# A change to a kernel

A Trainium2 kernel in raw Bass for eight cores. Each change is traced through the code before it is run; then its result is given, and at the end why.

## The inputs

From the reference program:

~~~python
kernel_name = 'mk_seq_postln_d1_jaxref_r8_99d7b2'
~~~

The reference program's inputs, by name, type and shape, before any split over the cores:

~~~text
L0_attn_x: float32 [32, 256, 128]
L0_attn_qkv_w: float32 [384, 128]
L0_attn_qkv_b: float32 [384]
L0_attn_proj_w: float32 [128, 128]
L0_attn_proj_b: float32 [128]
L0_ffn_ln1_w: float32 [128]
L0_ffn_c_attn_w: float32 [128, 384]
L0_ffn_c_proj_w: float32 [128, 128]
L0_ffn_ln2_w: float32 [128]
L0_ffn_router_w: float32 [128, 8]
L0_ffn_w1: float32 [128, 2048]
L0_ffn_w2: float32 [2048, 128]
~~~

## The kernel

This version passes the check below. Parts that the changes do not touch are left out, as marked.

~~~python
import numpy as np
import concourse.bass as bass
from concourse import mybir
from contextlib import ExitStack
CORES = 8
C = 128
SEQ, T = 32, 256
H, HD = 16, 8
E, F = 8, 256
P = 128
UNITS = SEQ // CORES
TILES = T // P
QUADS, J = 4, 4
PAIRS, SLOT = 2, 16
PARTS = 3
GROUP = 32
LANES = 4
DATA = GROUP - 1
CHUNKS = QUADS * 2
BANK = 512
NF = E * F // P
CONSTS = 2 + 2
HALF = H // 2
UPS = 4
MSCALE = 64.0
W2_SCALE = 64.0
MASKED = 60000.0
DIAG = 1024.0
EPS = 1e-5
SCALE = HD ** -0.5
BANKS = 8
PT_SLOTS = 6
WARM_PRODUCTS = 13
LAST_TILE = ("M", "down", UNITS - 1, TILES - 1)
LAST_ORDER = ([TILES - 1], range(TILES - 1))
ORDER = """
W split 0 | W busy 0 | A pack 0 | A in 0 | W load 0 | W busy 1 | W split 1 | A qk 0 0 | W busy 2 | A in 1 | A qk 0 1
A qk 1 0 | A qk 1 1 | W bias 0 | W split 2 | A in 2 | A v 0 | A in 3 | W load 1 | A max 0 0 | A max 0 1 | A max 0 2
A split 0 | W busy 3 | A max 0 3 | A qk 2 0 | A pack 1 | A qk 2 1 | W busy 4 | A mt 0 0 | A max 0 4 | W busy 5
A max 0 5 | W vals 0 | A v 1 | A exp 0 0 | A max 0 6 | W busy 6 | A max 0 7 | W load 2 | A v 2 | A exp 0 1
A max 1 0 | A mt 0 1 | A exp 0 2 | A max 1 1 | A qk 3 0 | A exp 0 3 | W load 3 | A max 1 2 | A qk 3 1 | A exp 0 4
A exp 0 5 | A pv 0 0 | A pack 2 | A max 1 3 | A exp 0 6 | A max 1 4 | A pv 0 1 | A max 1 5 | A exp 0 7 | A max 1 6
W vals 1 | A mt 1 0 | A pv 0 2 | A max 1 7 | A pv 0 3 | W vals 2 | A split 1 | A max 2 0 | A exp 1 0 | A exp 1 1
A mt 1 1 | A pack 3 | A ut 0 | A split 2 | A exp 1 2 | A max 2 1 | A ot 0 | A max 2 2 | W vals 3 | A xpb 0 | A xpb 1
A v 3 | A split 3 | A max 2 3 | A exp 1 3 | A proj 0 | A pv 1 0 | A exp 1 4 | A exp 1 5 | W load 4 | A max 2 4
A pv 1 1 | A mt 2 0 | A max 2 5 | A exp 1 6 | A exp 1 7 | A max 2 6 | A z 0 | A max 2 7 | A pv 1 2 | A exp 2 0
A max 3 0 | B in 0 | A pv 1 3 | A max 3 1 | A exp 2 1 | W load 5 | A mt 2 1 | A exp 2 2 | B pack 0 | A ut 1
A exp 2 3 | A max 3 2 | A max 3 3 | A ot 1 | B qk 0 | A proj 1 | A exp 2 4 | A pv 2 0 | A mt 3 0 | A exp 2 5
A max 3 4 | A exp 2 6 | W load 6 | A pv 2 1 | A max 3 5 | A max 3 6 | W load 7 | A exp 2 7 | A pv 2 2 | A max 3 7
A pv 2 3 | A exp 3 0 | A z 1 | B max 0 0 | A mt 3 1 | A exp 3 1 | A ut 2 | B max 0 1 | B in 1 | A ot 2 | A exp 3 2
B max 0 2 | B max 0 3 | B qk 1 | A exp 3 3 | A exp 3 4 | A xpb 2 | A xpb 3 | A pv 3 0 | B max 0 4 | A exp 3 5
A proj 2 | A exp 3 6 | A pv 3 1 | B max 0 5 | A exp 3 7 | B max 0 6 | B pack 1 | A pv 3 2 | A z 2 | A pv 3 3
B mt 0 0 | W load 8 | B max 0 7 | B max 1 0 | A ut 3 | W split 3 | W busy 7 | B mt 0 1 | B exp 0 0 | A ot 3 | B in 2
B v 0 | B exp 0 1 | A proj 3 | B exp 0 2 | B exp 0 3 | B max 1 1 | B qk 2 | B exp 0 4 | B pv 0 0 | B max 1 2
B exp 0 5 | B max 1 3 | B v 1 | A z 3 | B pv 0 1 | B max 1 4 | B in 3 | B exp 0 6 | B max 1 5 | B exp 0 7 | W load 9
B max 1 6 | B pack 2 | B max 1 7 | B v 2 | B qk 3 | B mt 1 0 | B max 2 0 | B max 2 1 | B pv 0 2 | W split 4
B max 2 2 | B pack 3 | B pv 0 3 | B mt 1 1 | B exp 1 0 | B max 2 3 | B ut 0 | B exp 1 1 | B v 3 | B max 2 4
B exp 1 2 | B mt 2 0 | B max 2 5 | B ot 0 | B exp 1 3 | B max 2 6 | B exp 1 4 | B max 2 7 | B exp 1 5 | B proj 0
B pv 1 0 | B exp 1 6 | B exp 1 7 | B max 3 0 | B pv 1 1 | B mt 2 1 | B exp 2 0 | B max 3 1 | B z 0 | B exp 2 1
B pv 1 2 | B max 3 2 | B exp 2 2 | B max 3 3 | B pv 1 3 | B exp 2 3 | B max 3 4 | B exp 2 4 | B max 3 5 | B ut 1
B mt 3 0 | M in 0 | B exp 2 5 | B pv 2 0 | B max 3 6 | B exp 2 6 | B exp 2 7 | B pv 2 1 | B max 3 7 | M rank 0
B exp 3 0 | M logits 0 | B exp 3 1 | B pv 2 2 | B mt 3 1 | B pv 2 3 | B ot 1 | B exp 3 2 | B exp 3 3 | B ut 2
B proj 1 | B ot 2 | M route 0 | B z 1 | B exp 3 4 | B exp 3 5 | B pv 3 0 | B exp 3 6 | B exp 3 7 | B proj 2
M up 0 0 | M in 1 | B pv 3 1 | B pv 3 2 | B z 2 | M up 0 1 | B pv 3 3 | M logits 1 | M up 0 2 | B ut 3 | M rank 1
M in 2 | M up 0 3 | B ot 3 | M up 1 0 | B proj 3 | M up 1 1 | M rank 2 | M logits 2 | B z 3 | M up 1 2 | M down 0 0
M down 0 1 | M in 3 | M up 1 3 | M up 2 0 | M rank 3 | M route 1 | M up 2 1 | M logits 3 | M up 2 2 | M down 1 0
M up 2 3 | M down 1 1 | M up 3 0 | M route 2 | M up 3 1 | M up 3 2 | M route 3 | M up 3 3 | M down 2 0 | M down 2 1
M out 0 | M out 1 | M down 3 0 | M down 3 1 | M end 0 | M out 2 | M end 1 | M rest 3 | M end 2 | M out 3 | M end 3
"""
def order_of(text):
    steps = [x.split() for x in text.replace("\n", "|").split("|") if x.strip()]
    return [tuple(int(w) if w.isdigit() else w for w in x) for x in steps]
D_STEPS = {("A", "in"), ("B", "in"), ("M", "in"), ("A", "qk"), ("B", "qk"), ("A", "max"), ("B", "max"), ("A", "ut"),
           ("B", "ut"), ("A", "proj"), ("B", "proj"), ("M", "down"), ("M", "rest"), ("W", "bias")}
A_STEPS = {(s, k) for s in "AB" for k in ("v", "mt", "exp", "pv", "ot")} | {("M", "logits"), ("M", "up")}
P_STEPS = {("W", "busy")}
BUSY_PRODUCTS = 6
def banks_of(step):
    return 2 if step[1] in ("max", "exp", "up", "down") and step != LAST_TILE else 1
def opens(step):
    return step[1] == "pv" and step[3] % 2 == 0
def places(steps):
    d_at, a_at, pt_at, last, first_bank, before = {}, {}, {}, {}, {}, {}
    user = [None] * BANKS
    used = [0] * BANKS
    open_banks = set()
    when = {x: n for n, x in enumerate(steps)}
    for x in steps:
        assert last.get(x[:2], ()) < x[2:], x
        last[x[:2]] = x[2:]
        if x[:2] in D_STEPS:
            d_at[x] = len(d_at)
        if x[:2] in A_STEPS and not opens(x):
            a_at[x] = len(a_at)
        if x[1] == "exp":
            pt_at[x] = len(pt_at)
        if x in first_bank:
            open_banks.remove(first_bank[x])
            used[first_bank[x]] = when[x] + 1
        elif x[:2] in D_STEPS | A_STEPS | P_STEPS:
            n = banks_of(x)
            b = min((b for b in range(0, BANKS, n) if not open_banks & set(range(b, b + n))), key=lambda b: max(used[b:b + n]))
            olds = {y for y in user[b:b + n] if y}
            before[x] = [max(ys, key=at.get) for at in (d_at, a_at) if (ys := [y for y in olds if y in at])]
            first_bank[x] = b
            reader = None if x[:2] in P_STEPS else x
            if opens(x):
                reader = (*x[:3], x[3] + 1)
                first_bank[reader], before[reader] = b, []
                open_banks.add(b)
            user[b:b + n], used[b:b + n] = [reader] * n, [when[x] + 1] * n
    exps = list(pt_at)
    for old, new in zip(exps, exps[PT_SLOTS:]):
        assert when[old[0], "pv", old[2], old[3] // 2] < when[new], (old, new)
    assert when["W", "split", 2] < when[exps[PT_SLOTS - 1]]
    for u in range(2, UNITS):
        assert when["M", "down", u - 2, TILES - 1] < when["M", "up", u, 0]
    return d_at, a_at, pt_at, first_bank, before
def program(nc, x, w_a, b_cols, bv_col, proj_a, pb_row, ln1, w_b, proj_b, ln2, router, w1, w2,
            rope, mask, tie, out):
    f32, f16, b16 = mybir.dt.float32, mybir.dt.float16, mybir.dt.bfloat16
    ALU, ACT, AX = mybir.AluOpType, mybir.ActivationFunctionType, mybir.AxisListType
    steps = order_of(ORDER)
    d_at, a_at, pt_at, first_bank, before = places(steps)
# ... lines 125 to 128 left out
    with ctx:
        def sb(name, shape, dt=f32):
            return ctx.enter_context(nc.sbuf_tensor(name, shape, dt))
        def each(name, shape, dt=f32, n=UNITS):
            return [sb(f"{name}{i}", shape, dt) for i in range(n)]
        def sem(name):
            return ctx.enter_context(nc.semaphore(name))
        def each_sem(name):
            return [sem(f"{name}{u}") for u in range(UNITS)]
# ... lines 138 to 142 left out
        projs = {"A": sb("proj_as", [P, C]), "B": sb("proj_bs", [P, C])}
# ... lines 144 to 147 left out
        ones = sb("ones", [1, P])
        bias = sb("bias", [P, C])
        halfc = sb("halfc", [P, 2, TILES])
        lnw = {"B": sb("ln1s", [P, 1]), "M": sb("ln2s", [P, 1])}
# ... lines 152 to 160 left out
        rot = sb("rot", [P, 2, 2, T])
        qs = each("qs", [P, 2, 2, T], f16)
        qk = each("qk", [P, QUADS, 2, T], f16)
        v = each("v", [P, TILES, H, 32])
        mx = each("mx", [P, 3, H], b16)
# ... lines 166 to 199 left out
        psum = ctx.enter_context(nc.psum_tensor("psum", [P, BANKS * BANK], f32))
# ... lines 201 to 206 left out
        split_w = sem("split_w")
        high_w = sem("high_w")
        w2_scaled, w2_high, w2_split = sem("w2_scaled"), sem("w2_high"), sem("w2_split")
        pool_low, vector_low = sem("pool_low"), sem("vector_low")
        hi_done = {s: sem(f"hi_done_{s}") for s in "ABM"}
        qk_hi = sem("qk_hi")
        parted = [sem("parted_q"), sem("parted_k")]
        scaled = each_sem("scaled")
        packed = {s: each_sem(f"packed_{s}") for s in "AB"}
        mrows = {s: [each_sem(f"mrows_{s}{h}") for h in range(2)] for s in "AB"}
        mx_joined = sem("mx_joined")
        masked = sem("masked")
        xpb_done = sem("xpb_done")
        x1_done, x12_done = sem("x1_done"), sem("x12_done")
        bv_spread = sem("bv_spread")
        stats_done = {s: sem(f"stats_done_{s}") for s in "ABM"}
        rstd_done = {s: sem(f"rstd_done_{s}") for s in "ABM"}
        z_done = {s: sem(f"z_done_{s}") for s in "AB"}
        ranked, odds_done, gate_done = sem("ranked"), sem("odds_done"), sem("gate_done")
        summed = sem("summed")
        out_done = sem("out_done")
        stats_last, rstd_last, out_last = sem("stats_last"), sem("rstd_last"), sem("out_last")
        out_stored = sem("out_stored")
        dve_link, pool_link = sem("dve_link"), sem("pool_link")
        def cut(i, n, of):
            return slice(i * n // of, (i + 1) * n // of)
        def half_of(i, n):
            return cut(i, n, 2)
        W_PIECES = 4
        ACT_LOADS = (
            ("w_q", ((wa_f[:, 0:2], w_a[:, 0:2]),)),
            ("w_kv", ((wa_f[:, 2:5], w_a[:, 2:5]),)),
        )
        SP_LOADS = (
            ("rope", ((ropes[:, :, :], rope), (bcol[:, :], b_cols))),
            ("rows", ((bv[:, :], bv_col), (pb[:, :], pb_row), (projs["A"][:, :], proj_a))),
            ("w_b", ((wb_f, w_b), (lnw["B"][:, :], ln1), (projs["B"][:, :], proj_b))),
        )
        LATE_LOADS = (
            ("mask", ((masks[:, :], mask),)),
            ("w1", ((rt_f[:, :], router), (lnw["M"][:, :], ln2), (ties[:, :, :], tie))),
            *(("w1", tuple((w1_f[i][:, cut(n, E * F // 2, W_PIECES)], w1[:, cut(W_PIECES * i + n, E * F, 2 * W_PIECES)]) for n in (k, k + 1)))
              for i in range(2) for k in (0, 2)),
            *(("w2", tuple((w2_f[i][:, cut(n, NF // 2, W_PIECES)], w2[:, cut(W_PIECES * i + n, NF, 2 * W_PIECES)]) for n in (k, k + 1)))
              for i in range(2) for k in (0, 2)),
        )
        LOADS = ACT_LOADS + SP_LOADS + LATE_LOADS
        loads_of = {k: 16 * sum(len(pairs) for name, pairs in LOADS if name == k) for k, _ in LOADS}
        def banks(step):
            return psum[:, first_bank[step] * BANK:(first_bank[step] + banks_of(step)) * BANK]
        def d_done(*step):
            return d_at[step] + 1
        def a_done(*step):
            return a_at[step] + 1
        def low_made(*step):
            mine = step in vector_lows
            ups = [x for x in steps if x[:2] == step[:2] and (x in vector_lows) == mine]
            return vector_low if mine else pool_low, ups.index(step) + 1
        def max_chunk(c):
            return c // 4 * 2 + c % 4 // 2, c % 2
        block = ctx.enter_context(nc.Block())
        @block.sync
        def _(sp):
            sp.dma_start(xin[0][:, :, :], x_v[0]).then_inc(x_loaded[0], 16)
            for k, pairs in SP_LOADS[:1]:
                for dst, src in pairs:
                    sp.dma_start(dst, src).then_inc(loaded[k], 16)
            for u in range(1, UNITS):
                sp.dma_start(xin[u][:, :, :], x_v[u]).then_inc(x_loaded[u], 16)
            for k, pairs in SP_LOADS[1:]:
                for dst, src in pairs:
                    sp.dma_start(dst, src).then_inc(loaded[k], 16)
            for s, step, *args in steps:
                u = args[0]
                if step == "pack":
                    if s == "A":
                        sp.wait_ge(scaled[u], 2)
                        for w in range(2):
                            sp.wait_ge(parted[w], u + 1)
                    else:
                        sp.wait_ge(a_free, a_done("A", "exp", u, CHUNKS - 1))
                        sp.wait_ge(d_free, d_done("B", "qk", u))
                    flat = qs[u][:, :, :, :].rearrange("p w a n -> p (w a) n")
                    for part, halves in enumerate((slice(0, 4, 2), slice(1, 3), slice(0, 4, 3))):
                        sp.dma_start(qk[u][part:P:LANES, :, :, :].rearrange("p q w n -> p (q w) n"), flat[:, halves, :]).then_inc(packed[s][u], 16)
                if step == "load":
                    k, pairs = LATE_LOADS[u]
                    for dst, src in pairs:
                        sp.dma_start(dst, src).then_inc(loaded[k], 16)
                if step == "mt":
                    h = args[1]
                    sp.wait_ge(a_free, a_done(s, "mt", u, h))
                    sp.dma_start(qk[u][DATA:P:GROUP, 2 * h:2 * h + 2, 0, :], mt[u][:, h, :]).then_inc(mrows[s][h][u], 16)
                if step == "end" and u < UNITS - 1:
                    sp.wait_ge(out_done, u + 1)
                    sp.dma_start(out_v[u], z[u][:, :, :]).then_inc(out_stored, 16)
            for n, tiles in enumerate(LAST_ORDER):
                sp.wait_ge(out_last, n + 1)
                cut = slice(tiles[0], tiles[-1] + 1)
                sp.dma_start(out_v[UNITS - 1][:, cut, :], z[UNITS - 1][:, cut, :]).then_inc(out_stored, 16)
            sp.wait_ge(out_stored, 16 * (UNITS - 1 + len(LAST_ORDER)))
        @block.gpsimd
        def _(pool):
            links = [0]
            def link(instruction):
                links[0] += 1
                instruction.then_inc(pool_link, 1)
                pool.wait_ge(pool_link, links[0])
            pool.memset(ones[:, :], 1.0).then_inc(ones_set, 1)
            link(pool.memset(idf[:, :], 1.0))
            for sign in (1, -1):
                last = pool.affine_select(out=idf[:, :], in_=idf[:, :], pattern=[[sign, P]], compare_op=ALU.is_ge, fill=0.0,
                                          base=0, channel_multiplier=-sign)
                if sign == 1:
                    link(last)
            last.then_inc(ident_made, 1)
            pool.memset(halfc[:, :, :], -0.5).then_inc(consts, 1)
            pool.memset(ec[:, :, :], float(np.e)).then_inc(consts, 1)
            pool.wait_ge(ident_made, 1)
            for s, step, *args in steps:
                u = args[0]
                at = (s, step, *args)
                if step == "vals":
                    link(pool.memset(v[u][:, :, :, :], 0.0))
                    for n in range(2):
                        to = SLOT * n + HD
                        pool.memset(v[u][:, :, n::2, to:to + 1], 1.0).then_inc(v_ones, 1)
                    if u == 0:
                        pool.tensor_copy(idb[:, :], idf[:, :]).then_inc(consts, 1)
                        pool.tensor_scalar(big[:, :], idf[:, :], DIAG, 0.0, ALU.mult, ALU.add).then_inc(consts, 1)
                        pool.wait_ge(loaded["rows"], loads_of["rows"])
                        pool.tensor_copy(bv_wide[:, :], bv[:, 0:1].to_broadcast([C, P])).then_inc(bv_spread, 1)
                        pool.wait_ge(consts, CONSTS)
                if (s, step) == ("A", "split"):
                    for w in (1, 0):
                        if (u, w) == (0, 1):
                            continue
                        pool.wait_ge(d_free, d_done("A", "qk", u, w))
                        link(pool.tensor_tensor(qs[u][:, w, 0, :], rot[:, w, 0, :], rot[:, w, 1, :], ALU.add))
                        link(pool.tensor_tensor(rot[:, w, 0, :], rot[:, w, 0, :], rot[:, w, 1, :], ALU.add))
                        pool.tensor_tensor(qs[u][:, w, 1, :], rot[:, w, 0, :], qs[u][:, w, 0, :], ALU.subtract).then_inc(parted[w], 1)
                if at == ("W", "split", 4):
                    pool.wait_ge(loaded["w2"], loads_of["w2"])
                    for i in range(2):
                        pool.tensor_scalar(w2_f[i], w2_f[i], W2_SCALE, 0.0, ALU.mult, ALU.add).then_inc(w2_scaled, 1)
                    for i in range(2):
                        pool.wait_ge(w2_high, i + 1)
                        pool.tensor_tensor(w2s[:, 1, half_of(i, NF), :], w2_f[i], w2s[:, 0, half_of(i, NF), :], ALU.subtract).then_inc(w2_split, 1)
                if step == "up" and at not in vector_lows:
                    c = args[1]
                    pool.wait_ge(a_free, a_done(*at))
                    chunk = slice(UPS * c, UPS * (c + 1))
                    pool.tensor_tensor(hid[u % 2][:, 1, chunk, :], hid_f[c % 2][:, :, :], hid[u % 2][:, 0, chunk, :], ALU.subtract).then_inc(pool_low, 1)
                if (s, step) == ("A", "xpb"):
                    pool.wait_ge(d_free, max(d_done("A", "in", u), d_done("W", "bias", 0)))
                    pool.tensor_tensor(xin[u][:, :, :], xin[u][:, :, :], bias[:, :].unsqueeze(1).to_broadcast([P, TILES, C]), ALU.add).then_inc(xpb_done, 1)
                if (s, step) == ("B", "exp"):
                    c = args[1]
                    pool.wait_ge(a_free, a_done("B", "exp", u, c))
                    blocks = pt[pt_at["B", "exp", u, c] % PT_SLOTS][:, :, 0:2 * T].rearrange("p h (b n) -> p h b n", b=2)[:, :, :, 0:P]
                    pool.affine_select(out=blocks, in_=blocks, pattern=[[0, 2], [0, 2], [1, P]], compare_op=ALU.is_ge, fill=0.0,
                                       base=0, channel_multiplier=-1).then_inc(masked, 1)
                if step == "rest" or at == ("M", "out", UNITS - 1):
                    n = int(step == "out")
                    cut = slice(LAST_ORDER[n][0], LAST_ORDER[n][-1] + 1)
                    pool.wait_ge(stats_last, n + 1)
                    pool.tensor_tensor(rstd[u][:, 0, cut], ve[u][:, 0, cut], halfc[:, 0, cut], ALU.pow).then_inc(rstd_last, 1)
                if step == "proj" or (step == "out" and u < UNITS - 1):
                    pool.wait_ge(stats_done[s], u + 1)
                    n = 2 if s == "A" else 1
                    pool.tensor_tensor(rstd[u][:, 0:n, :], ve[u][:, 0:n, :], halfc[:, 0:n, :], ALU.pow).then_inc(rstd_done[s], 1)
                if (s, step) == ("A", "z"):
                    pool.wait_ge(rstd_done["A"], u + 1)
                    for i in range(TILES):
                        last = pool.tensor_scalar(x1[u][:, i, :], ya[u][:, i, :], mv[u][:, i, 0:1], rstd[u][:, 0, i:i + 1], ALU.subtract, ALU.mult)
                    last.then_inc(x1_done, 1)
                if (s, step) == ("B", "z"):
                    pool.wait_ge(x1_done, u + 1)
                    pool.tensor_tensor(x12[u][:, :, :], x2[u][:, :, :], x1[u][:, :, :], ALU.add).then_inc(x12_done, 1)
                    pool.wait_ge(x12_done, u + 1)
                if step == "rank":
                    pool.wait_ge(ranked, u + 1)
                    pool.tensor_tensor(odds[u][:, :, :], ec[:, :, :], fall[u][:, :, :], ALU.pow).then_inc(odds_done, 1)
                if step == "down" and at != LAST_TILE:
                    i = args[1]
                    n = TILES * u + i
                    pool.wait_ge(d_free, d_done("M", "down", u, i))
                    t = tmp[n % 2]
                    for half in (4, 2, 1):
                        link(pool.tensor_tensor(t[:, 0:half, :], t[:, 0:half, :], t[:, half:2 * half, :], ALU.add))
                    pool.tensor_tensor(acc[u][:, i, :], t[:, 0, :], x12[u][:, i, :], ALU.add).then_inc(summed, 1)
                    pool.wait_ge(summed, n + 1)
        @block.scalar
        def _(act):
            for k, pairs in ACT_LOADS:
                for dst, src in pairs:
                    act.dma_start(dst, src).then_inc(loaded[k], 16)
            for s, step, *args in steps:
                u = args[0]
                at = (s, step, *args)
                if at in a_at:
                    n = a_at[at]
                    ps = banks(at)
                    act.wait_ge(a_full, n + 1)
                if at in (("W", "split", 0), ("W", "split", 1)):
                    k, groups = ("w_q", slice(0, 2)) if u == 0 else ("w_kv", slice(2, 5))
                    act.wait_ge(loaded[k], loads_of[k])
                    act.activation(wa[:, 0, groups, :], wa_f[:, groups], ACT.Copy).then_inc(high_w, 1)
                if at == ("W", "split", 2):
                    act.wait_ge(loaded["w_b"], loads_of["w_b"])
                    act.activation(wb[:, 0, :, :], wb_f, ACT.Copy, scale=lnw["B"][:, 0:1]).then_inc(high_w, 1)
                if at == ("W", "split", 3):
                    act.wait_ge(loaded["w1"], loads_of["w1"])
                    act.activation(rts[:, 0, :], rt_f[:, :], ACT.Copy, scale=lnw["M"][:, 0:1])
                    for i in range(2):
                        last = act.activation(w1s[:, 0, half_of(i, E * F)], w1_f[i], ACT.Copy, scale=lnw["M"][:, 0:1])
                    last.then_inc(high_w, 1)
                if at == ("W", "split", 4):
                    act.wait_ge(w2_scaled, 2)
                    for i in range(2):
                        act.activation(w2s[:, 0, half_of(i, NF), :], w2_f[i], ACT.Copy).then_inc(w2_high, 1)
                if step == "in":
                    act.wait_ge(d_full, d_at[at] + 1)
                    act.activation(xs[u][:, 0, :], banks(at)[:, 0:T], ACT.Copy).then_inc(hi_done[s], 1)
                if (s, step) == ("B", "qk"):
                    act.wait_ge(d_full, d_at[at] + 1)
                    act.activation(qs[u][:, :, 0, :], banks(at)[:, 0:2 * T].rearrange("p (w n) -> p w n", w=2), ACT.Copy).then_inc(qk_hi, 1)
                if step == "v":
                    act.wait_ge(v_ones, 2 * (u + 1))
                    pairs = v[u][:, :, :, :].rearrange("p t (m s) r -> p (t m) (s r)", s=2)
                    for i in range(2):
                        to = i * (32 + SLOT)
                        last = act.activation(pairs[:, :, to:to + HD], ps[:, 0:T].rearrange("p (m s d) -> p m s d", s=2, d=HD)[:, :, i, :], ACT.Copy)
                    last.then_inc(a_free, 1)
                if step == "mt":
                    act.activation(mt[u][:, args[1], :], ps[0:HALF, 0:T], ACT.Copy, scale=-1.0 / MSCALE).then_inc(a_free, 1)
                if step == "exp":
                    if pt_at[at] == PT_SLOTS - 1:
                        act.wait_ge(split_w, 3)
                    n = T + (T if s == "A" else P)
                    src = ps[:, :].rearrange("p (h n) -> p h n", h=2)[:, :, 0:n]
                    act.activation(pt[pt_at[at] % PT_SLOTS][:, :, 0:n], src, ACT.Exp, scale=SCALE).then_inc(a_free, 1)
                if step == "pv" and not opens(at):
                    if u >= 1:
                        act.wait_ge(d_free, d_done(s, "ut", u - 1))
                    act.activation(ut[s][:, args[1] // 2, :], ps[:, 0:T], ACT.Copy).then_inc(a_free, 1)
                if step == "logits":
                    act.activation(lg[u][:, :, :], ps[:, 0:TILES * E].rearrange("p (t e) -> p t e", e=E), ACT.Copy).then_inc(a_free, 1)
                if step == "ot":
                    act.activation(ot[u][:, :], ps[:, 0:T], ACT.Copy).then_inc(a_free, 1)
                if step == "up":
                    c = args[1]
                    n = UPS * u + c
                    if n >= 2:
                        act.wait_ge(*low_made("M", "up", (n - 2) // UPS, (n - 2) % UPS))
                    src = ps[:, :].rearrange("p (c n) -> p c n", c=UPS)
                    act.activation(hid_f[n % 2][:, :, :], src, ACT.Gelu)
                    act.activation(hid[u % 2][:, 0, UPS * c:UPS * (c + 1), :], src, ACT.Gelu).then_inc(a_free, 1)
        @block.tensor
        def _(pe):
            def three(dst, wide, moving, start=True, stop=True):
                for n, (a, b) in enumerate(((0, 0), (1, 0), (0, 1))):
                    last = pe.matmul(dst, wide(a), moving(b), start=start and n == 0, stop=stop and n == 2)
                return last
            def turned(dst, src):
                for i in range(TILES):
                    last = pe.transpose(dst[:, i * P:(i + 1) * P], src[:, i, :], idf[:, :])
                return last
            for _ in range(WARM_PRODUCTS):
                pe.matmul(psum[:, 0:T], nc.const_aps.tensor(1.0, [P, P], b16), nc.const_aps.tensor(1.0, [P, T], b16), start=True, stop=True)
            for s, step, *args in steps:
                u = args[0]
                at = (s, step, *args)
                if at in first_bank:
                    ps, full = banks(at), d_full if at in d_at else a_full
                    for old in before[at]:
                        if old in d_at:
                            pe.wait_ge(d_free, d_done(*old))
                        else:
                            pe.wait_ge(a_free, a_done(*old))
                if step == "busy":
                    for _ in range(BUSY_PRODUCTS):
                        pe.matmul(ps[:, 0:T], nc.const_aps.tensor(1.0, [P, P], b16), nc.const_aps.tensor(1.0, [P, T], b16), start=True, stop=True)
                if step == "in":
                    if s == "A":
                        pe.wait_ge(x_loaded[u], 16)
                        if u == 0:
                            pe.wait_ge(ident_made, 1)
                    else:
                        pe.wait_ge(z_done["A" if s == "B" else "B"], u + 1)
                    turned(ps, xin[u] if s == "A" else z[u]).then_inc(full, 1)
                if step == "bias":
                    pe.wait_ge(loaded["rows"], loads_of["rows"])
                    pe.wait_ge(ones_set, 1)
                    pe.wait_ge(bv_spread, 1)
                    pe.matmul(ps[:, 0:C], bv_wide[:, :], projs["A"][:, :], start=True, stop=False)
                    pe.matmul(ps[:, 0:C], ones[0:1, :], pb[0:1, :], start=False, stop=True).then_inc(full, 1)
                if step in ("qk", "v"):
                    w, groups = (wa, 4) if s == "A" else (wb, 2)
                    if u == 0:
                        pe.wait_ge(split_w, 3 if s == "B" else 1 if at == ("A", "qk", 0, 0) else 2)
                    pe.wait_ge(d_free, d_done(s, "in", u))
                if step == "qk":
                    gs = range(2) if s == "B" or args[1] == 0 else range(2, 4)
                    for n, g in enumerate(gs):
                        last = three(ps[:, n * T:(n + 1) * T], lambda a: w[:, a, g, :], lambda b: xs[u][:, b, :])
                    last.then_inc(full, 1)
                if step == "v":
                    for i in range(TILES):
                        last = three(ps[:, i * P:(i + 1) * P], lambda a: xs[u][:, a, i * P:(i + 1) * P], lambda b: w[:, b, groups, :])
                    last.then_inc(full, 1)
                if step == "max":
                    c = args[1]
                    q, pair = max_chunk(c)
                    if c == 0:
                        pe.wait_ge(packed[s][u], 16 * PARTS)
                    if s == "B" and (u, c) == (0, 0):
                        pe.wait_ge(loaded["mask"], loads_of["mask"])
                    for qt in (1, 0):
                        for i in range(2):
                            g = GROUP * (2 * pair + i)
                            keys = T if s == "A" or qt == 1 else P
                            to = i * BANK + (0 if qt == 1 else T)
                            last = pe.matmul(ps[:, to:to + keys], qk[u][g:g + DATA, q, 0, qt * P:(qt + 1) * P], qk[u][g:g + DATA, q, 1, 0:keys],
                                             start=s == "A" or qt == 1, stop=s == "A")
                    if s == "B":
                        for i in range(2):
                            last = pe.matmul(ps[:, i * BANK + P:i * BANK + 3 * P], big[:, :], masks[:, :].unsqueeze(1).to_broadcast([P, 2, P]),
                                             start=False, stop=True)
                    last.then_inc(full, 1)
                if step == "mt":
                    h = args[1]
                    if (s, u, h) == ("A", 0, 0):
                        pe.wait_ge(consts, CONSTS)
                    if s == "A":
                        pe.wait_ge(d_free, d_done(s, "max", u, 4 * h + 3))
                    else:
                        pe.wait_ge(mx_joined, 2 * u + h + 1)
                    for qt in range(TILES):
                        last = pe.matmul(ps[0:HALF, qt * P:(qt + 1) * P], mx[u][:, 2 - qt, HALF * h:HALF * (h + 1)], idb[:, :], start=True, stop=True)
                    last.then_inc(full, 1)
                if step == "exp":
                    c = args[1]
                    q, js = c // 2, (c % 2 * 2, c % 2 * 2 + 1)
                    if c % 4 == 0:
                        pe.wait_ge(mrows[s][c // 4][u], 16)
                    for kt in range(2):
                        for i, j in enumerate(js):
                            g = GROUP * j
                            start = P if s == "B" and kt else 0
                            to = i * BANK + kt * T
                            last = pe.matmul(ps[:, to:to + T - start], qk[u][g:g + GROUP, q, 1, kt * P:(kt + 1) * P], qk[u][g:g + GROUP, q, 0, start:T],
                                             start=True, stop=True)
                    last.then_inc(full, 1)
                if step == "pv":
                    q = args[1]
                    if q == 0:
                        pe.wait_ge(a_free, a_done(s, "v", u))
                    if s == "A":
                        pe.wait_ge(a_free, a_done("A", "exp", u, 2 * q + 1))
                    else:
                        pe.wait_ge(masked, CHUNKS * u + 2 * q + 2)
                    for kt in range(2):
                        start = P if s == "B" and kt else 0
                        for j in range(J):
                            probs = pt[pt_at[s, "exp", u, 2 * q + j // 2] % PT_SLOTS][:, j % 2, kt * T:(kt + 1) * T - start]
                            last = pe.matmul(ps[32 * j:32 * j + 32, start:T], v[u][:, kt, 2 * (J * (q // 2) + j) + q % 2, :], probs,
                                             start=kt == 0 and q % 2 == 0, stop=kt == 1 and q % 2 == 1)
                    if not opens(at):
                        last.then_inc(full, 1)
                if step == "ut":
                    pe.wait_ge(a_free, a_done(s, "pv", u, QUADS - 1))
                    for i in range(TILES):
                        for g in range(PAIRS):
                            to = (PAIRS * i + g) * P
                            last = pe.transpose(ps[:, to:to + P], ut[s][:, g, i * P:(i + 1) * P], idf[:, :])
                    last.then_inc(full, 1)
                if step == "ot":
                    pe.wait_ge(d_free, d_done(s, "ut", u))
                    turned(ps, o[u]).then_inc(full, 1)
                if step == "proj":
                    pe.wait_ge(a_free, a_done(s, "ot", u))
                    if (s, u) == ("B", 0):
                        pe.wait_ge(loaded["w_b"], loads_of["w_b"])
                    for i in range(TILES):
                        last = pe.matmul(ps[:, i * P:(i + 1) * P], ot[u][:, i * P:(i + 1) * P], projs[s][:, :], start=True, stop=True)
                    last.then_inc(full, 1)
                if step == "logits":
                    pe.wait_ge(d_free, d_done("M", "in", u))
                    if u == 0:
# ... lines 597 to 610 left out
                if step in ("down", "rest"):
# ... lines 612 to 617 left out
                    experts = range(E // 2, E) if step == "rest" else range(E // 2 if at == LAST_TILE else E)
                    for n, e in enumerate(experts):
                        for k in range(2):
                            f = 2 * e + k
# ... lines 622 to 625 left out
        def _(dve):
            links = [0]
            def link(instruction):
                links[0] += 1
                instruction.then_inc(dve_link, 1)
                dve.wait_ge(dve_link, links[0])
            def stats_of(src, u, tiles=range(TILES)):
                for i in tiles:
                    last = dve.bn_stats(stats[u][:, i, :], src[u][:, i, :])
                link(last)
                for i in tiles:
                    last = dve.bn_aggr(mv[u][:, i, :], stats[u][:, i, :])
                link(last)
                cut = slice(tiles[0], tiles[-1] + 1)
                return dve.tensor_scalar(ve[u][:, 0, cut], mv[u][:, cut, 1], EPS, None, ALU.add)
            def normalised(dst, src, u, k, tiles=range(TILES)):
                for i in tiles:
                    last = dve.tensor_scalar(dst[u][:, i, :], src[u][:, i, :], mv[u][:, i, 0:1], rstd[u][:, k, i:i + 1], ALU.subtract, ALU.mult)
                return last
            def wide(ap):
                return ap.unsqueeze(2).to_broadcast([P, TILES, E])
            def gated(dst, ps, i, es, u):
                n = es.stop - es.start
                return dve.tensor_tensor(dst[:, es, :], ps[:, 0:n * C].rearrange("p (e c) -> p e c", e=n),
                                         gate[u][:, i, es].unsqueeze(2).to_broadcast([P, n, C]), ALU.mult)
            for u in range(UNITS):
                for w, value in enumerate((0.0, MSCALE)):
                    twice = float(np.full(2, value, np.float16).view(np.float32)[0])
                    dve.memset(qk[u][:, :, w, :].bitcast(f32), twice).then_inc(scaled[u], 1)
            for s, step, *args in steps:
                u = args[0]
                at = (s, step, *args)
                if at in d_at:
                    n = d_at[at]
                    ps = banks(at)
                    dve.wait_ge(d_full, n + 1)
                if step == "bias":
                    dve.tensor_copy(bias[:, :], ps[:, 0:C]).then_inc(d_free, 1)
                if at in (("W", "split", 0), ("W", "split", 1)):
                    dve.wait_ge(high_w, u + 1)
                    groups = slice(0, 2) if u == 0 else slice(2, 5)
                    dve.tensor_tensor(wa[:, 1, groups, :], wa_f[:, groups], wa[:, 0, groups, :], ALU.subtract).then_inc(split_w, 1)
                if at == ("W", "split", 2):
                    dve.wait_ge(high_w, 3)
                    dve.scalar_tensor_tensor(wb[:, 1, :, :], wb_f, lnw["B"][:, 0:1], wb[:, 0, :, :], ALU.mult, ALU.subtract).then_inc(split_w, 1)
                if at == ("W", "split", 3):
                    dve.wait_ge(high_w, 4)
                    dve.scalar_tensor_tensor(rts[:, 1, :], rt_f[:, :], lnw["M"][:, 0:1], rts[:, 0, :], ALU.mult, ALU.subtract)
# ... lines 674 to 677 left out
                if step == "in":
                    dve.wait_ge(hi_done[s], u + 1)
                    dve.tensor_tensor(xs[u][:, 1, :], ps[:, 0:T], xs[u][:, 0, :], ALU.subtract).then_inc(d_free, 1)
                if (s, step) == ("A", "qk"):
                    if u == 0:
                        dve.wait_ge(loaded["rope"], loads_of["rope"])
                    w = args[1]
                    if u >= 1:
                        dve.wait_ge(parted[w], u)
                    for k in range(2):
                        last = dve.scalar_tensor_tensor(rot[:, w, k, :], ps[:, k * T:(k + 1) * T], bcol[:, 2 * w + k:2 * w + k + 1],
                                                        ropes[:, k, :], ALU.add, ALU.mult)
                    last.then_inc(d_free, 1)
                    if (u, w) == (0, 1):
                        dve.wait_ge(d_free, d_done(*at))
                        link(dve.tensor_tensor(qs[u][:, 1, 0, :], rot[:, 1, 0, :], rot[:, 1, 1, :], ALU.add))
                        link(dve.tensor_tensor(rot[:, 1, 0, :], rot[:, 1, 0, :], rot[:, 1, 1, :], ALU.add))
                        dve.tensor_tensor(qs[u][:, 1, 1, :], rot[:, 1, 0, :], qs[u][:, 1, 0, :], ALU.subtract).then_inc(parted[1], 1)
                if (s, step) == ("B", "qk"):
                    dve.wait_ge(qk_hi, u + 1)
                    dve.tensor_tensor(qs[u][:, :, 1, :], ps[:, 0:2 * T].rearrange("p (w n) -> p w n", w=2), qs[u][:, :, 0, :], ALU.subtract).then_inc(d_free, 1)
                if step == "max":
                    c = args[1]
# ... lines 701 to 705 left out
                    else:
                        blocks = ps[:, :].rearrange("p (h n) -> p h n", h=2)[:, :, 0:3 * P].rearrange("p h (b n) -> p b h n", b=3)
                        dve.tensor_reduce(mx[u][:, :, heads], blocks, AX.X, ALU.max).then_inc(d_free, 1)
                        if c % 4 == 3:
                            half = slice(HALF * (c // 4), HALF * (c // 4 + 1))
                            dve.wait_ge(d_free, d_done("B", "max", u, c))
                            dve.tensor_tensor(mx[u][:, 1, half], mx[u][:, 1, half], mx[u][:, 0, half], ALU.max).then_inc(mx_joined, 1)
                if step == "ut":
                    heads = ps[:, :].rearrange("p (h r) -> p h r", r=SLOT)
# ... lines 715 to 780 left out
                if step == "end":
# ... lines 782 to 784 left out
                    else:
                        for n, tiles in enumerate(LAST_ORDER):
                            dve.wait_ge(rstd_last, n + 1)
                            normalised(z, acc, u, 0, tiles).then_inc(out_last, 1)
_INS = ["x", "w_a", "b_cols", "bv_col", "proj_a", "pb_row", "ln1", "w_b", "proj_b", "ln2", "router", "w1", "w2",
# ... lines 790 to 803 left out
def kernel(L0_attn_x, L0_attn_qkv_w, L0_attn_qkv_b, L0_attn_proj_w, L0_attn_proj_b, L0_ffn_ln1_w,
# ... lines 805 to 810 left out
    w = np.asarray(L0_attn_qkv_w).reshape(3, C, C)
    bias = np.asarray(L0_attn_qkv_b).reshape(3, C)
    w_b = np.asarray(L0_ffn_c_attn_w).reshape(C, 3, C)
    arrays = {
        "x": np.asarray(L0_attn_x).reshape(SEQ * T, C),
        "w_a": np.stack([w[0][columns].T, w[0][swapped].T, w[1][columns].T, w[1][swapped].T, w[2][paired].T], axis=1),
        "b_cols": np.stack([bias[0][columns], bias[0][swapped], bias[1][columns], bias[1][swapped]], axis=1),
        "bv_col": bias[2][paired].reshape(C, 1),
        "proj_a": np.asarray(L0_attn_proj_w).T[paired],
        "pb_row": np.asarray(L0_attn_proj_b).reshape(1, C),
# ... lines 821 to 833 left out
    args = [nc.dram_tensor(f"in_{k}", shapes[k], mybir.dt.from_np(arrays[k].dtype), kind="ExternalInput").ap() for k in _INS]
    out = nc.dram_tensor("out_0", (rows, C), mybir.dt.float32, kind="ExternalOutput").ap()
# ... lines 836 to 841 left out
~~~

## The check

Each version is built for the chip and then run in the instruction-level simulator with its race detector on. The run must end, and the outputs must be finite and agree with the reference within bounds. A version can fail by a data race, a semaphore race, a deadlock, NaN or inf, wrong values, a read of memory that it has not written, or a refusal by the build. The simulator fills memory that was never written with NaN and refuses most reads of bytes that still belong to an earlier tile.

## Change 1, to the kernel above

~~~diff
--- before.py
+++ after.py
@@ -278,7 +278,13 @@
                     sp.dma_start(dst, src).then_inc(loaded[k], 16)
             for s, step, *args in steps:
                 u = args[0]
-                if step == "pack":
+                at = (s, step, *args)
+                if at == ("A", "pack", 0):
+                    sp.wait_ge(scaled[0], 1)
+                    sp.wait_ge(parted[0], 1)
+                    for part, half in enumerate((0, 1, 0)):
+                        sp.dma_start(qk[0][part:P:LANES, :, 0, :], qs[0][:, 0, half, :]).then_inc(packed["A"][0], 16)
+                elif step == "pack":
                     if s == "A":
                         sp.wait_ge(scaled[u], 2)
                         for w in range(2):
@@ -428,6 +434,11 @@
                 if step == "in":
                     act.wait_ge(d_full, d_at[at] + 1)
                     act.activation(xs[u][:, 0, :], banks(at)[:, 0:T], ACT.Copy).then_inc(hi_done[s], 1)
+                if at == ("A", "pack", 0):
+                    act.wait_ge(scaled[0], 2)
+                    act.wait_ge(parted[1], 1)
+                    for part, half in enumerate((0, 0, 1)):
+                        act.dma_start(qk[0][part:P:LANES, :, 1, :], qs[0][:, 1, half, :]).then_inc(packed["A"][0], 16)
                 if (s, step) == ("B", "qk"):
                     act.wait_ge(d_full, d_at[at] + 1)
                     act.activation(qs[u][:, :, 0, :], banks(at)[:, 0:2 * T].rearrange("p (w n) -> p w n", w=2), ACT.Copy).then_inc(qk_hi, 1)
@@ -519,7 +530,7 @@
                     c = args[1]
                     q, pair = max_chunk(c)
                     if c == 0:
-                        pe.wait_ge(packed[s][u], 16 * PARTS)
+                        pe.wait_ge(packed[s][u], 16 * PARTS * (2 if (s, u) == ("A", 0) else 1))
                     if s == "B" and (u, c) == (0, 0):
                         pe.wait_ge(loaded["mask"], loads_of["mask"])
                     for qt in (1, 0):
~~~

### Trace

1. Hunks in order.
 - Hunk 1 (SP): defines `at`; for `("A","pack",0)` it waits `scaled[0]` at 1 and `parted[0]` at 1, then issues three DMAs from `qs[0][:, 0, half, :]` to `qk[0][part:P:LANES, :, 0, :]`, each adding 16 to `packed["A"][0]`. Other packs move under `elif`.
 - Hunk 2 (ACT): at the same step it waits `scaled[0]` at 2 and `parted[1]` at 1, then issues three DMAs from `qs[0][:, 1, half, :]` to `qk[0][part:P:LANES, :, 1, :]`, adding 16 each to the same semaphore.
 - Hunk 3 (PE): the `A max 0 0` wait on `packed["A"][0]` becomes 96; all others stay at 48.

2. Which halves go where? The old code flattened `qs` as (w a): index 0 is q high, 1 is q low, 2 is k high, 3 is k low. `slice(0, 4, 2)` takes 0 and 2, `slice(1, 3)` takes 1 and 2, `slice(0, 4, 3)` takes 0 and 3. So q used halves 0, 1, 0 and k used halves 0, 0, 1. The new tuples `(0, 1, 0)` on SP and `(0, 0, 1)` on ACT give the same bytes.

3. Shapes. The destination `qk[0][part:P:4, :, 0, :]` is 32 x 4 x 256, or 32768 elements; the source `qs[0][:, 0, half, :]` is 128 x 256, also 32768. In row order, source partition 4p+q lands at destination row p, block q, as in the old form, where (p, q, w) was filled from (4p+q, w). Both are f16, so no cast is requested, and SP and ACT are the HWDGE issuers in the Trainium skill's DMA page. Partitions are stepped by dim 0 alone on both sides. The operands close as legal.

4. Does the weaker `scaled[0]` wait on SP expose the k memset? DVE runs `for w, value in enumerate((0.0, MSCALE))`, so the first increment belongs to the `w = 0` memset, and SP writes only index 0 of that axis. ACT writes index 1 and waits for 2. Both increments come from one engine whose queue is strict FIFO by the Trainium skill's PSUM page. The suspicion closes on `sp.wait_ge(scaled[0], 1)` guarding just the plane it overwrites.

5. Semaphore total. SP adds 3 x 16 = 48 and ACT adds 3 x 16 = 48, giving 96. PE waits `16 * PARTS * 2` = 96, with `PARTS = 3`. Two queues share the semaphore, but the only visible wait is for the full sum, so no partial count can satisfy it. For `("A", 1)` and all of B the factor is 1, and the SP `elif` path still adds 48. The counts agree.

6. Now the position of the ACT insertion. The ACT block walks `for s, step, *args in steps`, one queue in program order. `ORDER` begins `W split 0 | W busy 0 | A pack 0 | A in 0 | W load 0 | W busy 1 | W split 1 | A qk 0 0 | W busy 2 | A in 1 | A qk 0 1`. Hence ACT meets:
 - `W split 0`: waits `loaded["w_q"]`, writes `wa`, `high_w` becomes 1.
 - `W busy 0`: nothing on ACT.
 - `A pack 0`: passes `act.wait_ge(scaled[0], 2)` after the DVE memsets, then stops at `act.wait_ge(parted[1], 1)`.
 - `A in 0`: would run the Copy into `xs[0][:, 0, :]` with `.then_inc(hi_done[s], 1)`.

 Within one walk, the `if step == "in"` branch for `A in 0` belongs to a later trip than the pack, so it follows the pack wait.

7. Who can raise `parted[1]` to 1? Two writers are printed. DVE does so at `(u, w) == (0, 1)` inside `A qk 0 1`, by `.then_inc(parted[1], 1)`. Pool does so in `A split u`, by `.then_inc(parted[w], 1)`, but skips `(0, 1)`; its first such increment for w = 1 is at u = 1, after `pool.wait_ge(d_free, d_done("A", "qk", 1, 1))`.

8. Following the DVE writer backwards. DVE at `A qk 0 1` waits `d_full` for that step, so it needs PE to finish the product. PE, for any qk, runs `pe.wait_ge(d_free, d_done(s, "in", u))`. The first D step in `ORDER` is `A in 0`, so `d_at` is 0 and the wait is `d_free >= 1`. The first DVE increment of `d_free` is in `A in 0`: `dve.wait_ge(hi_done[s], u + 1)`, then `tensor_tensor(...).then_inc(d_free, 1)`. The memsets and `W split 0` on DVE raise other semaphores, `scaled` and `split_w`.

 `hi_done["A"]` reaches 1 through the ACT Copy of `A in 0`, the one printed increment. ACT stands one step before it.

9. Could the cycle be escaped?
 - PE performs `W busy 0`, transposes `A in 0` (`d_full` becomes 1), performs `W busy 1`, then halts at `A qk 0 0` on `d_free >= 1`.
 - DVE finishes eight memsets and `W split 0`, passes `d_full >= 1`, and halts on `hi_done["A"] >= 1`.
 - Pool's later `A split 1` needs `d_done("A","qk",1,1)`, which is further along the stuck DVE walk. Its `A split 0` needs `qk 0 0`, equally stuck.
 - SP waits at `parted[0] >= 1`, which comes from Pool's `A split 0`.

 The cycle is ACT on `parted[1]`, DVE on `hi_done["A"]`, with PE held by `d_free`. No timing or DMA latency enters it. Left-out lines may hold other increments, but the printed in-order chain shows each semaphore's producer.

10. Why did the same early pack suit SP? SP has no product needed by `A in 0`: `xin[u]` and the rope loads are issued before its step loop, and `w_q` and `w_kv` come from ACT before its loop. SP blocking early merely postpones `W load 0` and later loads. ACT is on the critical producer chain, so the schedule position carries a different meaning there.

11. Remaining places. Would the ACT reads of `qs[0]` conflict with the later `B qk` write to `qs[0]`? PE waits for 96 before `A max 0 0`, and all B work on unit 0 depends on that chain, so reuse would be ordered. The data planes written by SP and ACT are disjoint. Neither matters once the queue has stopped.

12. Forecast: the mapping, counts and operands hold, but ACT waits for `parted[1]` ahead of the `A in 0` copy which that semaphore transitively needs. This happens on every schedule, before any output or plausible race, so a deadlock is the first failure expected.

Verdict before the run: it deadlocks (chance of passing: 2 in 100).

### Result

The version deadlocked.

~~~text
DeadlockException: Deadlock detected!
simulate(): machine quiescent with 47 timeline(s) still parked — deadlock:
  core 0 I-182: parked on SemWait { wait: SyncWait { sync_type: semaphore, id: 101, ant_name: Some("d_free"), wait_mode: sem_ge_imm, wait_value: Some(2), wait_reg: None }, receive_overhead_ns: 35 }
  core 0 I-3013: parked on SemWait { wait: SyncWait { sync_type: semaphore, id: 127, ant_name: Some("hi_done_A"), wait_mode: sem_ge_imm, wait_value: Some(1), wait_reg: None }, receive_overhead_ns: 7 }
[cut]
~~~

## Trying a fix

Steps 8 and 9 found it: `hi_done_A` at 1 is DVE's wait in `A in 0`; `d_free` at 2 is Pool's for `A qk 0 0`; the rest is cut. The ACT pack belongs after `A in 1`, whose copy DVE also needs before `A qk 0 1`.

~~~diff
--- before.py
+++ after.py
@@ -435,5 +435,5 @@
                     act.wait_ge(d_full, d_at[at] + 1)
                     act.activation(xs[u][:, 0, :], banks(at)[:, 0:T], ACT.Copy).then_inc(hi_done[s], 1)
-                if at == ("A", "pack", 0):
+                if at == ("A", "qk", 0, 1):
                     act.wait_ge(scaled[0], 2)
                     act.wait_ge(parted[1], 1)
~~~

At `A qk 0 1`, ACT has already issued `W split 1` and the copies of `A in 0` and `A in 1`, so PE and DVE can reach the first `parted[1]` increment. Pool's next one follows it, because DVE waits for 1 before `A qk 1 1`. PE still counts 96, now from two issuing engines, before any reader or later writer of those planes. That shared semaphore, never reached in simulation, is the main remaining risk. Chance of passing: 88 in 100.

The patched version passed the check.

The run confirms that the two-engine count of 96 passes in the simulator; the patched version was not run on a chip. The patch cures the fault and keeps the split of the pack over SP and ACT. No run tested SP's weaker `scaled[0]` wait alone. ACT's `W split 2` and its `A in 2` copy now stand behind the wait for `parted[1]`. The printed code shows no other place to mend.

## Why change 1 failed

The rule comes from the code. The ACT block walks `steps` in order, and a wait holds every later instruction of that queue.

In the kernel before the change only SP acted on `pack`, so the early place held back only SP's own later DMAs.

A chip would hang as well: the cycle lies in the program's own waits, and the Trainium skill's page on debugging hangs lists unsatisfiable semaphore waits as a cause.

The trace in hindsight. Steps 6 to 8 decided it, and they hold. The result settles step 9's doubt about increments in left-out lines: none freed the cycle. The pass of the patched version, with hunks 1 and 3 unchanged and hunk 2 only moved to a later step, supports steps 2, 3 and 5 in the simulator.

To carry over. When work with a wait is moved to another engine's in-order queue, check that the wait does not stand ahead of any instruction of that same queue on which the awaited increment depends, directly or through other engines.
